# A change to a kernel

A Trainium2 kernel in raw Bass. Each change is traced through the code before it is run; then its result is given, and at the end why.

## The inputs

From the reference program:

~~~python
kernel_name = 'mk_xattn_ffn_d1_seqx_r4_3c2c3c'
~~~

The reference program's inputs, by name, type and shape:

~~~text
x: float32 [16, 256, 256]
ctx_1024: float32 [16, 256, 256]
L0_xattn_ifgate_w: float32 [16, 768]
L0_xattn_ifgate_b: float32 [16]
L0_xattn_outnorm_w: float32 [256]
L0_ffn_w1_w: float32 [1024, 256]
L0_ffn_w1_s: float32 [1024]
L0_ffn_w2_w: float32 [1024, 256]
L0_ffn_w2_s: float32 [1024]
L0_ffn_h1_w: float32 [1024, 1024]
L0_ffn_h1_s: float32 [1024]
L0_ffn_h2_w: float32 [1024, 1024]
L0_ffn_h2_s: float32 [1024]
L0_ffn_w3_w: float32 [256, 1024]
L0_ffn_w3_s: float32 [256]
~~~

## The kernel

This version passes the check below. Parts that the changes do not touch are left out, as marked.

~~~python
from contextlib import ExitStack
import numpy as np
import concourse.bass as bass
from concourse import mybir
ALU = mybir.AluOpType
ACT = mybir.ActivationFunctionType
AX = mybir.AxisListType
F32 = mybir.dt.float32
F32R = mybir.dt.float32r
BF16 = mybir.dt.bfloat16
I32 = mybir.dt.int32
P = 128
BATCH, SEQ, DIM = 16, 256, 256
HEADS, DH = 8, 32
HID = 1024
TILES = SEQ // P
CH = DIM // P
KH = HID // P
ROWGRP = P // DH
DV = DH + 1
STRIP = 32
STRIPS = P // STRIP
CAP = 15.0
# ... lines 24 to 27 left out
W = 2
PAIRS = BATCH // W
NT = W * SEQ
Q = W * TILES
BH = W * HEADS
UNIT = 1024
# ... lines 34 to 38 left out
UNITS = UNIT_W3 + KH * DIM // UNIT
COLS = UNITS * UNIT
LOADS = ((0, 2), (0, 2), (1, 2), (1, 2), (1, 1), (1, 3), (2, 4), (2, 4), (3, 2))
LAYERS = 4
GELU = 4
STAGE = 4
RAW = 4
# ... lines 46 to 54 stand in the diff
MIX_STEPS = 8 + RSQRT_STEPS + 1
GATE_STEPS = 3
SCAN_STEPS = 6
# ... lines 58 to 61 left out
def build(nc, x, x_t, ctx_tok, ctx_t, gate_w, gate_b, outnorm_w, w_cols, scales, w3_s, out):
    with ExitStack() as stack:
        def sb(name, shape, dt=F32):
            return stack.enter_context(nc.sbuf_tensor(name, shape, dt))
        def sem(name):
# ... lines 67 to 79 stand in the diff
        work = sb("work", [P, GELU, NT])
        xs = [sb(f"xs{n}", [P, Q, DIM]) for n in range(2)]
        z = sb("z", [P, Q, DIM])
        zT_buf = sb("zT", [P, CH, NT])
        ctxT_buf = sb("ctxT", [P, CH, NT])
        v_aug = sb("v_aug", [P, Q, HEADS, DV])
        rows = sb("rows", [ROWS, SEQ])
        state = sb("state", [P, W * HEADS * DV])
        num = sb("num", [P, Q * HEADS * DV])
        cols = sb("cols", [P, TILES, ROWS])
        e_cols = sb("e_cols", [P, TILES, 2, BH])
        floor = sb("floor", [P, W, TILES, HEADS])
# ... lines 92 to 98 stand in the diff
        ident_half = num[:, 672:672 + P // 2].bitcast(BF16)
        future_half = num[:, 736:736 + P // 2].bitcast(BF16)
        gw_plain = w3s_b[:].rearrange("p (c g) -> p c g", g=2 * ROW_FLOOR)
        gain_b = sb("gain_b", [P, DIM])
# ... lines 103 to 109 stand in the diff
        stats = sb("stats", [P, Q, 6])
        mv = sb("mv", [P, Q, 2])
        minus_mean = sb("minus_mean", [P, Q])
        moments = sb("moments", [P, 2, Q])
        nw = sb("nw", [P, 4, Q])
        rms = sb("rms", [P, 4, Q * HEADS])
        den = sb("den", [P, 2, Q * HEADS])
        inexact = sb("inexact", [P, UNITS])
        inexact_sum = sb("inexact_sum", [P, 1])
        general = sb("general", [1, 1], I32)
        ones = sb("ones", [P, 1])
        ps_f = stack.enter_context(nc.psum_tensor("ps_f", [P, 4, NT], F32))
        ps_a = stack.enter_context(nc.psum_tensor("ps_a", [P, 4, NT], F32))
# ... lines 123 to 128 left out
        s_gain = sem("s_gain")
        s_gw = sem("s_gw")
        s_gw_plain = sem("s_gw_plain")
# ... lines 132 to 138 stand in the diff
        s_square = sem("s_square")
        s_gained = sem("s_gained")
        s_floored = sem("s_floored")
# ... lines 142 to 173 left out
        s_ctxT = [sem(f"s_ctxT{n}") for n in range(2)]
# ... lines 175 to 179 left out
        s_xT = sem("s_xT")
        s_xT_centred = sem("s_xT_centred")
# ... lines 182 to 194 stand in the diff
        s_mall = [sem(f"s_mall{n}") for n in range(W)]
        s_colT = sem("s_colT")
# ... lines 197 to 225 left out
        s_mm = sem("s_mm")
# ... lines 227 to 236 left out
        def first(j):
            return isinstance(j, int) and j == 0
        def zT(j):
            return work[:, 0:CH] if first(j) else zT_buf[:]
        def ctxT(j):
            return work[:, CH:2 * CH] if first(j) else ctxT_buf[:]
        def moment_spread(k):
            per_token = z[:].rearrange("p q d -> p (q d)").rearrange("p (k t q) -> p k q t", k=2, q=Q)[:, k]
            return per_token.rearrange("p (o q) t -> p o q t", o=1).to_broadcast([P, CH, Q, P])
        def by_tile(a):
# ... lines 247 to 257 stand in the diff
        mixed = z[:].rearrange("p q d -> p (q d)")
        keys_part = zT_buf[0:GATE_COLS, 0, 0:SEQ]
        CENTRED = (2, 3)
        def gate_of(j):
            return ps_a[:, 3, 0:SEQ] if isinstance(j, int) and j == 1 else gate_out
        def x1_first(q):
            return ps_f[:, q, 0:DIM]
# ... lines 265 to 278 left out
        def reuse(eng, semaphore, value):
            if not (isinstance(value, int) and value <= 0):
                eng.wait_ge(semaphore, value)
        def score_tiles(b):
            return decay[:, b * HEADS * SEQ:(b + 1) * HEADS * SEQ].rearrange("p (c r n) -> p c r n", c=CH, r=ROWGRP)
        def decay_of(b, h, t):
            at = ((b * HEADS + h) * TILES + t) * P
# ... lines 286 to 288 left out
        def weights_in(eng, layer):
            eng.wait_ge(s_wgt[layer], 16 * sum(n == layer for n, _ in LOADS))
# ... lines 291 to 306 left out
        def _(sp):
            def load_z(j):
                if j > W:
                    sp.wait_ge(s_zTe, j)
                else:
                    sp.wait_ge(s_zT, j)
# ... lines 313 to 320 left out
            def load_xT(j):
                sp.wait_ge(s_farmm, j)
                sp.dma_start(zT(j), x_t[j]).then_inc(s_xT, 16)
            def load_ctxT(j):
                reuse(sp, s_qk, W * j if j > 1 else 0)
                sp.dma_start(ctxT(j), ctx_t[j]).then_inc(s_ctxT[j % 2], 16)
            def load_v(j):
                reuse(sp, s_pv, Q * j)
                reuse(sp, s_kwt, j)
                sp.dma_start(v_aug[:], ctx_tok[j]).then_inc(s_v, 16)
# ... lines 331 to 336 stand in the diff
                    reuse(sp, s_mall[b], 16 * (j - 1))
                sp.dma_start(m_rows, m_row).then_inc(s_mst, 16)
            def spread_max(j):
# ... lines 340 to 345 left out
                for b in range(W):
                    part = slice(b * HEADS, (b + 1) * HEADS)
# ... lines 348 to 364 left out
            def load_raw(n):
                if n < RAW:
                    sp.wait_ge(s_mix, MIX_STEPS * (PAIRS - 1))
# ... lines 368 to 371 left out
            sp.dma_start(gw_in, gate_w).then_inc(s_gw, 16)
# ... lines 373 to 377 left out
            sp.dma_start(gain_b[:], outnorm_w.to_broadcast([P, DIM])).then_inc(s_gain, 16)
# ... lines 379 to 381 left out
            sp.wait_ge(s_gate, 2)
            sp.dma_start(w3s_b[:], w3_s.to_broadcast([P, DIM])).then_inc(s_w3s, 16)
            load_v(1)
            keep_x1(0)
            for i in range(PAIRS):
                j, g = i + 1, i + 2
                if j < PAIRS and j > 1:
                    load_x(j)
                if g < PAIRS:
                    load_z(g)
                    load_ctxT(g)
# ... lines 393 to 398 stand in the diff
                    keep_rows(g)
                    spread_max(g)
                if i == PAIRS - 2:
                    for n in range(COMPARED_BEFORE_LAST + RAW):
                        load_raw(n)
                if i == PAIRS - 1:
# ... lines 405 to 412 left out
            sp.wait_ge(s_x1kept, 16 * PAIRS)
            sp.wait_ge(s_out, 16 * PAIRS)
            def general_path(i):
# ... lines 416 to 419 left out
                for q, u in enumerate(ORDER):
# ... lines 421 to 424 left out
                    else:
                        sp.wait_ge(s_mm, 2 * KH * g + q - 2 * STAGE + 1)
# ... lines 427 to 436 left out
        def _(pool):
            pool.memset(gb_in[:], 0.0).then_inc(s_gb0, 1)
            def load_weights(loads):
                for n in loads:
                    layer, units = LOADS[n]
                    start = sum(u for _, u in LOADS[:n]) * UNIT
                    part = slice(start, start + units * UNIT)
                    pool.dma_start(wgt[:, part], w_cols[:, part]).then_inc(s_wgt[layer], 16)
            def place_gate_weights():
                pool.wait_ge(s_gw, 16)
                pool.wait_ge(s_gw_plain, 1)
                dst = gw_plain.rearrange("p c (k e) -> p c k e", k=2)[:, :, :, HEADS:2 * HEADS]
# ... lines 449 to 469 stand in the diff
                reuse(pool, s_z2T, j)
                for b in range(W):
# ... lines 472 to 474 left out
            def first_gain():
# ... lines 476 to 478 left out
                for q, ready in enumerate((s_near_first, s_num_first, s_near, s_num)):
# ... lines 480 to 495 left out
            pool.affine_select(out=head_mask[:], in_=head_mask[:], compare_op=ALU.is_ge, fill=0.0, base=0,
                               pattern=[[0, CH], [-DH, ROWGRP], [0, DV]], channel_multiplier=1).then_inc(s_ident, 1)
            pool.wait_ge(s_ident, 7)
            pool.affine_select(out=head_mask[:], in_=head_mask[:], compare_op=ALU.is_ge, fill=0.0, base=DH - 1,
# ... lines 500 to 502 left out
            pool.tensor_copy(ident_half, ident[:]).then_inc(s_half_const, 1)
            pool.tensor_copy(future_half, future[:]).then_inc(s_half_const, 1)
# ... lines 505 to 511 stand in the diff
            load_weights((5, 6, 7, 8))
            for j in range(1, PAIRS):
                weigh_keys(j)
            def general_path(i):
                pool.sem_inc(s_alone, 1)
# ... lines 517 to 528 stand in the diff
                    act.wait_ge(s_zT_first, 1)
                    act.activation(zT(j)[:, 0], source[:, 0], ACT.Copy).then_inc(s_zTe_first, 1)
# ... lines 531 to 554 stand in the diff
                if j >= 2:
                    act.wait_ge(s_num, j)
                if j == 1:
                    act.wait_ge(s_num, 1)
                act.activation(f_row, rows[ROW_FLOOR:GATE_COLS], ACT.Exp, scale=-CAP).then_inc(s_gact, 1)
                act.wait_ge(s_gact, GATE_STEPS * j + 2)
                act.activation(f_row, f_row, ACT.Ln, bias=1.0).then_inc(s_gact, 1)
# ... lines 562 to 572 left out
            def decays(j, b):
                for n in range(CH * b, CH * (b + 1)):
                    act.wait_ge(s_mask, MASK_STEPS * j + n + 1)
                    part = decay[:, n * ROWGRP * SEQ:(n + 1) * ROWGRP * SEQ]
                    act.activation(part, part, ACT.Exp, scale=-1.0).then_inc(s_exp, 1)
            def first_decays(c):
                act.wait_ge(s_mask, 2 * c + 2)
                part = decay[:, c * ROWGRP * SEQ:(c + 1) * ROWGRP * SEQ]
                act.activation(part, part, ACT.Exp, scale=-1.0).then_inc(s_exp, 1)
            def masked_decays(bank):
                act.wait_ge(s_spread, HEADS // 2 + bank + 1)
                for h in (2 * bank, 2 * bank + 1):
                    for t in range(TILES):
                        row = ROW_G + HEADS + h
                        last = act.activation(decay_of(1, h, t), spread_out(h)[:, t * P:(t + 1) * P], ACT.Exp,
                                              scale=-1.0, bias=cols[:, t, row:row + 1])
                if bank % 2:
                    last.then_inc(s_exp, 1)
            def first_near(b, done):
                act.wait_ge(s_pv, TILES * (b + 1))
                near = value_out(0, b, 0)
                act.activation(num[:].rearrange("p (b t e) -> p b t e", b=W, t=TILES)[:, b, 0], near, ACT.Copy).then_inc(done, 1)
# ... lines 595 to 601 left out
            def take_near(j):
                dst = num[:].rearrange("p (b t e) -> p b t e", b=W, t=TILES)[:, :, 0]
                act.wait_ge(s_pv, Q * j + W)
                act.activation(dst, ps_a[:, 2:4, 0:HEADS * DV], ACT.Copy).then_inc(s_near, 1)
            def root(n, logs, v, y):
# ... lines 607 to 609 left out
                act.activation(y, logs, ACT.Exp, scale=-0.5).then_inc(s_root, 1)
            def keep_keys_part():
                act.wait_ge(s_keys_part, 1)
                act.activation(keys_part, gate_of(1)[0:GATE_COLS], ACT.Copy).then_inc(s_keys_kept, 1)
            def centre_first():
                act.wait_ge(s_mean, 1)
                for q in CENTRED:
                    act.activation(z2[:, q], x1_first(q), ACT.Identity, bias=minus_mean[:, q:q + 1]).then_inc(s_centred, 1)
            def scale_first():
                act.wait_ge(s_norm_root, 1)
                for n, q in enumerate(CENTRED):
                    act.wait_ge(s_centred, n + 1)
                    act.activation(z2[:, q], z2[:, q], ACT.Copy, scale=nw[:, 3, q:q + 1]).then_inc(s_z2_scaled, 1)
            def take_z2T(j):
                if first(j):
                    act.wait_ge(s_z2T_first, 1)
                    act.activation(z2_hi[:, 0], ps_a[:, 0], ACT.Copy).then_inc(s_z2hi_first, 1)
                    act.wait_ge(s_z2T, 1)
                    act.activation(z2_hi[:, 1], ps_a[:, 1], ACT.Copy).then_inc(s_z2hi, 1)
                    return
                act.wait_ge(s_z2T, j + 1)
                act.activation(z2_hi, ps_a[:, 0:CH], ACT.Copy).then_inc(s_z2hi, 1)
            def silu(i, m):
                bank = (turn_of(i) + 2 * m) % 4
                act.wait_ge(s_a, KH * i + m + 1)
                act.activation(work[:, m % 2], ps_f[:, bank], ACT.Silu, scale=scl[:, 0, m:m + 1]).then_inc(s_silu, 1)
            def hi_1(i, m):
                act.wait_ge(s_hf, KH * i + m + 1)
                act.activation(h_hi[0][:, m], work[:, 2 + m % 2], ACT.Copy).then_inc(s_hi1, 1)
            def gelu(i, layer, m):
                n = 2 * KH * i + KH * layer + m
                act.wait_ge(s_mm, n + 1)
                if layer == 0 and m < GELU:
                    act.wait_ge(s_lo1, KH * i + KH)
                else:
                    act.wait_ge(s_lo, n - GELU + 1)
# ... lines 646 to 653 stand in the diff
                for m in range(KH):
                    silu(i, m)
                    if m >= 1:
# ... lines 657 to 662 left out
                    for b in range(W):
                        decays(j, b)
                for m in range(KH):
# ... lines 666 to 678 stand in the diff
                    if g_stage and m == 7:
                        take_cols(g)
                if a_stage:
                    take_z2T(j)
            act.dma_start(xs[0][:, TILES:Q], x[0][:, TILES:Q]).then_inc(s_x_first[1], 16)
            act.dma_start(ctxT(0), ctx_t[0]).then_inc(s_ctxT[0], 16)
# ... lines 685 to 695 left out
            first_decays(0)
            masked_decays(0)
# ... lines 698 to 704 stand in the diff
            take_zT(1)
            root(1, rms[:, 1, 0:Q * HEADS], rms[:, 0, 0:Q * HEADS], rms[:, 3, 0:Q * HEADS])
# ... lines 707 to 722 left out
        def _(dve):
            count = {}
            def link(chain, base, ins):
                count[chain] = count.get(chain, 0) + 1
                ins.then_inc(chain, 1)
                dve.wait_ge(chain, base + count[chain])
# ... lines 729 to 746 left out
            def first_norm_stats(src):
# ... lines 748 to 754 left out
                dve.tensor_scalar(nw[:, 0, 0:Q], mv[:, :, 1], LN_EPS, None, ALU.add).then_inc(s_var, 1)
            def first_norm_apply(root, src, dst, done):
                dve.wait_ge(s_root, root + 1)
                newton(nw, Q)
                for q in range(Q):
                    dve.tensor_scalar(dst[:, q], src[:, q], mv[:, q, 0:1], nw[:, 3, q:q + 1], ALU.subtract, ALU.mult).then_inc(done, 1)
                dve.wait_ge(done, Q)
            def norm_stats(chain, j, src):
                base = NORM_STEPS * j - NORM_STEPS
# ... lines 764 to 787 left out
            def norm_1_apply(j):
                if plain(j):
                    dve.wait_ge(s_zT, j)
                norm_apply(j, xs[j], z, s_z)
            def keep_moments(j):
                reuse(dve, s_moments_out, 16 * (j - W))
                dve.tensor_copy(moments[:, 0], mv[:, :, 0])
                dve.tensor_copy(moments[:, 1], nw[:, 3, 0:Q]).then_inc(s_moments, 1)
            def norm_in_place(j):
                dve.wait_ge(s_moments_in, 16 * (j - W) + 16)
                dve.wait_ge(s_xT, 16 * (j - W) + 16)
# ... lines 799 to 817 stand in the diff
                f = f_row
                dve.tensor_tensor_scan(f, f, f, 0.0, ALU.add, ALU.max).then_inc(s_scan, 1)
            def shift_g(j):
# ... lines 821 to 823 left out
                g = rows[ROW_G:ROW_G + BH]
                dve.scalar_tensor_tensor(g, g, CAP, f, ALU.mult, ALU.add).then_inc(s_scan, 1)
# ... lines 826 to 836 left out
            def offsets(j):
# ... lines 838 to 840 left out
                dve.tensor_tensor(rows[ROW_FLOOR:GATE_COLS], f, m, ALU.subtract).then_inc(s_scan, 1)
                dve.tensor_scalar(rows[ROW_CHUNK:ROWS, 0:P], g[:, 0:P], c, None, ALU.subtract).then_inc(s_scan, 1)
                dve.tensor_scalar(rows[ROW_CHUNK:ROWS, P:SEQ], m[:, P:SEQ], -1.0, c, ALU.mult, ALU.add).then_inc(s_scan, 1)
# ... lines 844 to 853 left out
            def masks(j):
                dve.wait_ge(s_cols, j + 1)
                for b in range(W):
                    dve.wait_ge(s_mall[b], 16 * j)
                    for c in range(CH):
                        for h in range(c * ROWGRP, (c + 1) * ROWGRP):
                            for t in range(TILES):
                                part = decay_of(b, h, t)
# ... lines 862 to 884 left out
            def take_far(j):
# ... lines 886 to 888 left out
                dve.tensor_tensor(far, ps_a[:, 0:W, 0:HEADS * DV].rearrange("p b (h d) -> p b h d", d=DV), u, ALU.mult)\
                   .then_inc(s_far, 1)
            def take_num(j):
                dve.wait_ge(s_far, j + 1)
                dve.wait_ge(s_pv, Q * j + Q)
                dst = num[:].rearrange("p (b t e) -> p b t e", b=W, t=TILES)[:, :, 1]
                dve.tensor_tensor(dst, ps_a[:, 2:4, 0:HEADS * DV], state[:].rearrange("p (b n) -> p b n", b=W), ALU.add)\
# ... lines 896 to 902 stand in the diff
                far = state[:].rearrange("p (b n) -> p b n", b=W)[:, b]
                dve.tensor_tensor(dst, value_out(0, b, 1), far, ALU.add).then_inc(s_num if b else s_num_first, 1)
                dve.wait_ge(s_num if b else s_num_first, 1)
            def first_reduce(t):
# ... lines 907 to 909 left out
                link(s_lead, 0, dve.tensor_reduce(sums, squares, AX.X, ALU.add))
            def first_residual():
                dve.wait_ge(s_zT, 2)
                for q in range(Q):
                    at = slice(q * HEADS, (q + 1) * HEADS)
# ... lines 915 to 918 left out
            def keep_first_x1(half):
                dve.wait_ge(s_mixed, Q)
                dve.wait_ge(s_x1, Q)
                at = slice(half * TILES, (half + 1) * TILES)
                dve.tensor_tensor(xs[0][:, at], z[:, at], xs[0][:, at], ALU.add).then_inc(s_resid, 1 + half)
            def first_norm_2_stats():
# ... lines 925 to 931 left out
                dve.tensor_scalar(nw[:, 0, 0:Q], mv[:, :, 1], LN_EPS, None, ALU.add).then_inc(s_var, 1)
                dve.tensor_scalar(minus_mean[:], mv[:, :, 0], -1.0, None, ALU.mult).then_inc(s_mean, 1)
            def first_norm_2_apply():
                dve.wait_ge(s_root, 3)
                newton(nw, Q, s_norm_root)
                for q in range(Q):
                    if q not in CENTRED:
                        dve.tensor_scalar(z2[:, q], x1_first(q), mv[:, q, 0:1], nw[:, 3, q:q + 1], ALU.subtract, ALU.mult).then_inc(s_z2_first, 1)
            def first_divide():
# ... lines 941 to 944 left out
                dve.scalar_tensor_tensor(den[:, 0], den[:, 0], BACKEND_EPS,
                                         floor[:].rearrange("p b t h -> p (b t h)"), ALU.add, ALU.max).then_inc(s_floored, 1)
                dve.wait_ge(s_floored, 1)
                link(s_lead, 0, dve.reciprocal(den[:, 1], den[:, 0]))
            def first_mix():
                link(s_lead, 0, dve.tensor_tensor(rms[:, 2], rms[:, 2], den[:, 1], ALU.mult))
                link(s_lead, 0, dve.scalar_tensor_tensor(rms[:, 2], rms[:, 2], 1.0 / DH, den[:, 1], ALU.mult, ALU.mult))
                dve.tensor_scalar(rms[:, 0], rms[:, 2], RMS_EPS, None, ALU.add).then_inc(s_var, 1)
# ... lines 953 to 955 left out
            def mix_divide(j):
                count[s_mix] = 0
                base = MIX_STEPS * (j - 1)
# ... lines 959 to 966 left out
            def mix_square(j):
                base = MIX_STEPS * (j - 1)
# ... lines 969 to 974 left out
            def mix_rsqrt(j):
                base = MIX_STEPS * (j - 1)
# ... lines 977 to 979 left out
            def residual(j):
# ... lines 981 to 991 left out
                dve.tensor_tensor(kept, h, kept, ALU.add).then_inc(s_resid, 1)
                dve.wait_ge(s_resid, n + 3)
            def take_z2T(j):
                if first(j):
                    dve.wait_ge(s_z2hi_first, 1)
                    dve.tensor_tensor(z2_lo[:, 0], ps_a[:, 0], z2_hi[:, 0].bitcast(F32), ALU.subtract).then_inc(s_z2lo_first, 1)
                    dve.wait_ge(s_z2hi, 1)
                    dve.tensor_tensor(z2_lo[:, 1], ps_a[:, 1], z2_hi[:, 1].bitcast(F32), ALU.subtract).then_inc(s_z2lo, 1)
                    return
                dve.wait_ge(s_z2hi, j + 1)
                dve.tensor_tensor(z2_lo, ps_a[:, 0:CH], z2_hi.bitcast(F32), ALU.subtract).then_inc(s_z2lo, 1)
# ... lines 1003 to 1011 left out
            def lo_1(i, m):
                dve.wait_ge(s_hi1, KH * i + m + 1)
                dve.tensor_tensor(h_lo[0][:, m], work[:, 2 + m % 2], h_hi[0][:, m].bitcast(F32), ALU.subtract).then_inc(s_lo1, 1)
            def lo(i, layer, m):
                dve.wait_ge(s_hi, 2 * KH * i + KH * layer + m + 1)
                dve.tensor_tensor(h_lo[1 - layer][:, m], work[:, m % GELU], h_hi[1 - layer][:, m].bitcast(F32),
                                  ALU.subtract).then_inc(s_lo, 1)
            def finish(i):
                kept = resident(i)[:].rearrange("p (b t) d -> p b (t d)", b=W)
                scale = w3s_b[:].rearrange("p (o d) -> p o d", o=1).to_broadcast([P, TILES, DIM])
                if first(i):
                    dve.wait_ge(s_w3s, 16)
                for b in range(W):
                    dve.wait_ge(s_ymm, Q * i + W * TILES - W + b + 1)
                    bank = (turn_of(i) + b) % 4
                    dve.tensor_tensor(y_tmp[:, b].rearrange("p (t d) -> p t d", t=TILES),
                                      ps_f[:, bank].rearrange("p (t d) -> p t d", t=TILES), scale, ALU.mult).then_inc(s_ysc, 1)
                if isinstance(i, int):
                    dve.wait_ge(s_x1kept, 16 * i + 16)
                for b in range(W):
                    dve.wait_ge(s_ysc, W * i + b + 1)
                    dve.tensor_tensor(kept[:, b], y_tmp[:, b], kept[:, b], ALU.add).then_inc(s_y, 1)
            def decide():
                dve.wait_ge(s_inexact_all, 1)
                dve.tensor_scalar(general[:], ps_a[0:1, 0, 0:1], 0.0, None, ALU.is_gt).then_inc(s_general, 1)
            def finish_last(i):
                for q in range(Q):
                    b, t = q // TILES, q % TILES
                    at, bank = slice(t * DIM, (t + 1) * DIM), (turn_of(i) + q) % 4
# ... lines 1041 to 1052 left out
                    dve.tensor_tensor(kept, y_tmp[:, b, at], kept, ALU.add).then_inc(s_y if t else s_tail_y, 1)
# ... lines 1054 to 1062 left out
            def sum_inexact():
                dve.wait_ge(s_inexact, UNITS)
                dve.tensor_reduce(inexact_sum[:], inexact[:], AX.X, ALU.add).then_inc(s_inexact_sum, 1)
            def batch(i, a_stage, g_stage, last=False):
# ... lines 1067 to 1078 left out
                for m in range(KH):
# ... lines 1080 to 1084 left out
                    if g_stage and m == 4:
# ... lines 1086 to 1090 left out
                        take_far(j)
                    if g_stage and m == 6:
# ... lines 1093 to 1101 stand in the diff
                if a_stage:
                    mix_square(j)
                    mix_rsqrt(j)
                    residual(j)
                    norm_2_stats(j, xs[j % 2])
                for m in range(KH):
                    lo(i, 1, m)
# ... lines 1109 to 1120 stand in the diff
                    elif a_stage and not g_stage and m >= KH - COMPARED_BEFORE_LAST:
                        compare(m - KH + COMPARED_BEFORE_LAST)
# ... lines 1123 to 1130 left out
            dve.memset(rows[:], 0.0).then_inc(s_cleared, 1)
            dve.memset(state[:, 0:2 * SEQ], 0.0).then_inc(s_cleared, 1)
# ... lines 1133 to 1135 left out
            dve.tensor_scalar(gb[:], gb_in[:], 1.0 / CAP, None, ALU.mult).then_inc(s_gb, 1)
# ... lines 1137 to 1176 left out
        def _(pe):
# ... lines 1178 to 1182 left out
            def turn_z(j):
# ... lines 1184 to 1188 left out
                turn(z, ps_a[:, 0:CH], s_zT)
            def turn_first(src, ready, half_done, done):
                for q in range(Q):
                    pe.wait_ge(ready, q + 1)
                    for c in range(CH):
                        last = pe.transpose(ps_a[:, c, q * P:(q + 1) * P], src[:, q, c * P:(c + 1) * P], ident[:])
                        if q == Q - 1:
# ... lines 1196 to 1203 stand in the diff
                for c in range(CH):
                    if first(j) and base == 0:
                        pe.wait_ge(s_zTe if c else s_zTe_first, 1)
                    for b in range(W):
                        at = slice(HEADS * (1 - b), HEADS * (1 - b) + GATE_COLS)
                        last = pe.matmul(to, gw_plain[:, base + c, at], source[:, c, b * SEQ:(b + 1) * SEQ],
                                         start=(base == CH and b == 0 and c == 0), stop=(base == 0 and b == W - 1 and c == CH - 1))
                return last
            def plain_gates_keys(j):
                pe.wait_ge(s_gw_plain, 3)
                pe.wait_ge(s_ctxT[j], 16)
                if j:
                    to = gate_of(1)[0:GATE_COLS]
                    for c in range(CH):
                        for b in range(W):
                            at = slice(HEADS * (1 - b), HEADS * (1 - b) + GATE_COLS)
# ... lines 1220 to 1224 left out
            def plain_gates_normed(j):
                if not first(j):
                    pe.wait_ge(s_zTe, j + 1)
                plain_gates(j, zT(j), 0).then_inc(s_gate, 1)
# ... lines 1229 to 1251 left out
            def spread_maxima(b, h0):
                for h in (h0, h0 + 1):
                    row = b * HEADS + h
                    last = pe.matmul(spread_out(h), ident[:, row:row + 1].to_broadcast([P, P]), state[:, SEQ:2 * SEQ],
                                     start=True, stop=b == 0)
                    if b:
                        later = future_half.rearrange("p (o n) -> p o n", o=1).to_broadcast([P, TILES, P])
                        last = pe.matmul(spread_out(h).rearrange("p (o n) -> p o n", o=TILES), ident_half, later,
# ... lines 1260 to 1283 stand in the diff
                for t in range(TILES):
                    last = pe.transpose(rows_out[:, t * ROWS:(t + 1) * ROWS], rows[:, t * P:(t + 1) * P], ident[0:ROWS, 0:ROWS])
                last.then_inc(s_colT, 1)
            def scores(j, b):
                if b == 0:
                    pe.wait_ge(s_zTe, j + 1)
                    pe.wait_ge(s_cols, j + 1)
                    reuse(pe, s_z2lo, j)
                    reuse(pe, s_num, j)
# ... lines 1293 to 1296 left out
                for t in range(TILES):
                    for c in range(CH):
                        for r in range(ROWGRP):
                            d = slice(r * DH, (r + 1) * DH)
                            col = (c * TILES + t) * P
                            at = slice((b * TILES + t) * P, (b * TILES + t + 1) * P)
                            last = pe.matmul(score_out(j, b, r)[:, col:col + P], ctxT(j)[d, c, at], zT(j)[d, c, at], start=True, stop=True)
                last.then_inc(s_qk, 1)
            def make_state(j):
                pe.wait_ge(s_kwt, j + 1)
                pe.wait_ge(s_smat, SMAT_STEPS * j + (ROWGRP if first(j) else SMAT_STEPS))
                for b in range(W):
                    for h in range(HEADS):
                        strip = slice(h % ROWGRP * DH, (h % ROWGRP + 1) * DH)
# ... lines 1311 to 1313 left out
            def values_of_head(j, b, h, t):
                for n in range(STRIPS):
                    strip = slice(n * STRIP, (n + 1) * STRIP)
# ... lines 1317 to 1319 left out
            def first_values(b, part):
                pe.wait_ge(s_smat, ROWGRP * b + 2 * part + 2)
                for r in FIRST_WEIGHED[2 * part:2 * part + 2]:
                    for h in (r, r + ROWGRP):
                        for t in range(TILES):
                            if (b, part) == (0, 1):
                                for n in range(W):
                                    strip = slice(n * P // W, (n + 1) * P // W)
# ... lines 1328 to 1338 left out
            def read_state(j):
                pe.wait_ge(s_state, j + 1)
                for b in range(W):
                    at = slice((b * TILES + 1) * P, (b * TILES + 2) * P)
# ... lines 1343 to 1354 left out
            def swiglu(i, m, as_is):
# ... lines 1356 to 1361 left out
                for half, base in enumerate((UNIT_W1, UNIT_W2)):
                    if as_is and m % per == 0:
                        pe.wait_ge(*unit_landed(i - PAIRS, base + m // per))
# ... lines 1365 to 1378 left out
            def hidden(i, layer, m, ks, as_is):
# ... lines 1380 to 1382 left out
                if ks[0] == 0:
                    if as_is:
                        pe.wait_ge(*unit_landed(i - PAIRS, unit))
# ... lines 1386 to 1398 left out
                if ks[-1] == KH - 1:
                    last.then_inc(s_mm, 1)
# ... lines 1401 to 1413 left out
            def count_inexact():
                pe.wait_ge(s_inexact_sum, 1)
                pe.matmul(ps_a[0:1, 0, 0:1], inexact_sum[:], ones[:], start=True, stop=True).then_inc(s_inexact_all, 1)
            def project(i, as_is, final):
                per = UNIT // DIM
                def part(b, t, ks):
# ... lines 1420 to 1422 left out
                    for k in ks:
                        if as_is and k % per == 0:
                            pe.wait_ge(*unit_landed(i - PAIRS, UNIT_W3 + k // per))
                        pe.wait_ge(s_lo, 2 * KH * i + KH + max(k + 1, 5 + n))
                        w = columns(UNIT_W3 + k // per, k % per * DIM, DIM, as_is)
                        to = ps_f[:, bank, col:col + DIM]
# ... lines 1429 to 1569 left out
    for k, r0 in enumerate((ROW_G, ROW_FLOOR)):
# ... lines 1571 to 1583 left out
~~~

## The check

Each version is built for the chip and then run in the instruction-level simulator with its race detector on. The run must end, and the outputs must be finite and agree with the reference within bounds. A version can fail by a data race, a semaphore race, a deadlock, NaN or inf, wrong values, a read of memory that it has not written, or a refusal by the build. The simulator fills memory that was never written with NaN and refuses most reads of bytes that still belong to an earlier tile.

## Change 1, to the kernel above

~~~diff
--- before.py
+++ after.py
@@ -46,9 +46,6 @@
 ROW_G, ROW_FLOOR, ROW_CHUNK = 0, 32, 64
 ROWS = ROW_CHUNK + BH
 GATE_COLS = ROW_FLOOR + BH
-ROW_LOW = 64
-SPLIT_COLS = ROW_LOW + GATE_COLS
-SPLIT_WIDTH = SPLIT_COLS + HEADS
 COMPARED_BEFORE_LAST = 6
 RSQRT_STEPS = 11
 NORM_STEPS = 3 + RSQRT_STEPS
@@ -67,13 +64,12 @@
             return stack.enter_context(nc.semaphore(name))
         x1_kept = nc.dram_tensor("x1_kept", [PAIRS, P, Q, DIM], F32, kind="Internal").ap()
         m_rows = nc.dram_tensor("m_rows", [BH, SEQ], F32, kind="Internal").ap()
+        gate_rows = nc.dram_tensor("gate_rows", [P, P], F32, kind="Internal").ap()
         moment_rows = nc.dram_tensor("moment_rows", [2, P, Q], F32, kind="Internal").ap()
         wgt = sb("wgt", [P, COLS], F32R)
         h_hi = [sb(f"h_hi{n}", [P, KH, NT], F32R) for n in range(2)]
         h_lo = [sb(f"h_lo{n}", [P, KH, NT], F32R) for n in range(2)]
         z2_hi, z2_lo = h_hi[1][:, 0:CH], h_lo[1][:, 0:CH]
-        keys_hi, keys_lo = h_hi[0][:, 4:4 + CH], h_lo[0][:, 4:4 + CH]
-        normed_hi, normed_lo = h_hi[0][:, 6:6 + CH], h_lo[0][:, 6:6 + CH]
         decay = sb("decay", [P, BH * SEQ])
         stage = decay
         h_sq = decay[:, 0:Q * DIM]
@@ -92,7 +88,6 @@
         k_wt = num[:, 0:W * HEADS * DH].rearrange("p (b h d) -> p b h d", b=W, d=DH)
         heads = num[:].rearrange("p (n e) -> p n e", e=DV)
         gw_in = num[:, 512:512 + 3 * CH * 2 * HEADS].rearrange("p (c g) -> p c g", g=2 * HEADS)
-        gw = num[:, 608:608 + 2 * CH * 2 * HEADS].rearrange("p (c g) -> p c g", g=2 * HEADS)
         z2 = num[:, 0:Q * DIM].rearrange("p (q d) -> p q d", q=Q)
         y_tmp = num[:, 0:Q * DIM].rearrange("p (b n) -> p b n", b=W)
         w3s_b = sb("w3s_b", [P, DIM])
@@ -103,7 +98,8 @@
         ident = sb("ident", [P, P])
         future = sb("future", [P, P])
         head_mask = sb("head_mask", [P, CH, ROWGRP, DV])
-        gw_split = sb("gw_split", [P, 2 * CH, SPLIT_WIDTH], F32R)
+        gw = sb("gw", [P, 2 * CH, STRIP])
+        gates_in = sb("gates_in", [GATE_COLS, SEQ])
         scl = sb("scl", [P, 4, KH])
         gb_in = sb("gb_in", [GATE_COLS, 1])
         gb = sb("gb", [GATE_COLS, 1])
@@ -132,7 +128,6 @@
         s_spread = sem("s_spread")
         s_gw_clear = sem("s_gw_clear")
         s_gw_whole = sem("s_gw_whole")
-        s_gw_split = sem("s_gw_split")
         s_lead = sem("s_lead")
         s_x_first = [sem(f"s_x_first{n}") for n in range(W)]
         s_half_const = sem("s_half_const")
@@ -182,13 +177,10 @@
         s_z = sem("s_z")
         s_zT = sem("s_zT")
         s_zTe = sem("s_zTe")
-        s_keys_hi = sem("s_keys_hi")
-        s_keys_lo = sem("s_keys_lo")
-        s_zhi = sem("s_zhi")
-        s_zlo = sem("s_zlo")
         s_gate = sem("s_gate")
-        s_gate_low = sem("s_gate_low")
-        s_gate_sum = sem("s_gate_sum")
+        s_gate_strips = sem("s_gate_strips")
+        s_gate_out = sem("s_gate_out")
+        s_gate_in = sem("s_gate_in")
         s_gact = sem("s_gact")
         s_scan = sem("s_scan")
         s_mst = sem("s_mst")
@@ -247,11 +239,11 @@
             return a.rearrange("p c (q t) -> p c q t", q=Q)
         def plain(j):
             return j < W
-        gate_low = decay[0:GATE_COLS, Q * DIM:Q * DIM + SEQ]
-        gate_sum = decay[0:GATE_COLS, Q * DIM + SEQ:Q * DIM + 2 * SEQ]
+        gate_strips = decay[:, Q * DIM:Q * DIM + P]
         f_row = state[0:BH, 0:SEQ]
         m_row = state[0:BH, SEQ:2 * SEQ]
         gate_out = ps_a[:, 2, 0:SEQ]
+        strips_out = ps_a[:, 2, 0:P]
         rows_out = ps_a[:, 2, SEQ:SEQ + TILES * ROWS]
         FIRST_WEIGHED = (2, 3, 0, 1)
         gained = work[:, CH:2 * CH].rearrange("p c n -> p (c n)")
@@ -331,6 +323,18 @@
             def load_x(j):
                 reuse(sp, s_out, 16 * (j - 1))
                 sp.dma_start(xs[j % 2][:], x[j]).then_inc(s_xin[j % 2], 16)
+            def sort_gates(j):
+                sp.wait_ge(s_gate_strips, j - W + 1)
+                reuse(sp, s_gate_in, 16 * W * 2 * (j - W))
+                sp.dma_start(gate_rows, gate_strips).then_inc(s_gate_out, 16)
+                sp.wait_ge(s_gate_out, 16 * (j - W) + 16)
+                reuse(sp, s_gact, GATE_STEPS * (j - 1) + 1 if j > W else 0)
+                by_head = gate_rows.rearrange("(b t y) n -> b y t n", b=W, t=TILES)
+                for k, r0 in enumerate((ROW_G, ROW_FLOOR)):
+                    for b in range(W):
+                        at = slice(r0 + b * HEADS, r0 + (b + 1) * HEADS)
+                        sp.dma_start(gates_in[at].rearrange("h (t n) -> h t n", t=TILES), by_head[b, k * HEADS:(k + 1) * HEADS])\
+                          .then_inc(s_gate_in, 16)
             def keep_rows(j):
                 sp.wait_ge(s_scan, SCAN_STEPS * j + 3)
                 for b in range(W):
@@ -393,6 +397,7 @@
                     spread_moments(g)
                     load_xT(g)
                     load_v(g)
+                    sort_gates(g)
                 if j < PAIRS:
                     keep_x1(j)
                 if g < PAIRS:
@@ -449,21 +454,11 @@
                 src = gw_in.rearrange("p c (k g) -> p c k g", k=2)
                 pool.tensor_copy(dst[:, 0:CH], src[:, 0:CH]).then_inc(s_gw_plain, 1)
                 pool.tensor_tensor(dst[:, CH:2 * CH], src[:, CH:2 * CH], src[:, 2 * CH:3 * CH], ALU.add).then_inc(s_gw_plain, 1)
-            def split_gate_weights():
-                pool.memset(gw_split[:].bitcast(F32), 0.0).then_inc(s_gw_clear, 1)
-                pool.tensor_copy(gw[:, 0:CH], gw_in[:, 0:CH]).then_inc(s_gw_whole, 1)
-                pool.tensor_tensor(gw[:, CH:2 * CH], gw_in[:, CH:2 * CH], gw_in[:, 2 * CH:3 * CH], ALU.add).then_inc(s_gw_whole, 1)
-                pool.wait_ge(s_gw_whole, 2)
+            def place_sorted_gate_weights():
+                pool.memset(gw[:], 0.0).then_inc(s_gw_clear, 1)
                 pool.wait_ge(s_gw_clear, 1)
-                for k, r0 in enumerate((ROW_G, ROW_FLOOR)):
-                    at = slice(HEADS + r0, 2 * HEADS + r0)
-                    pool.tensor_copy(gw_split[:, :, at], gw[:, :, k * HEADS:(k + 1) * HEADS]).then_inc(s_gw_split, 1)
-                pool.wait_ge(s_gw_split, 2)
-                for k, r0 in enumerate((ROW_G, ROW_FLOOR)):
-                    at = slice(HEADS + r0, 2 * HEADS + r0)
-                    low = slice(ROW_LOW + HEADS + r0, ROW_LOW + 2 * HEADS + r0)
-                    pool.tensor_tensor(gw_split[:, :, low], gw[:, :, k * HEADS:(k + 1) * HEADS], gw_split[:, :, at].bitcast(F32),
-                                       ALU.subtract).then_inc(s_gw_split, 1)
+                pool.tensor_copy(gw[:, 0:CH, 0:2 * HEADS], gw_in[:, 0:CH]).then_inc(s_gw_whole, 1)
+                pool.tensor_tensor(gw[:, CH:2 * CH, 0:2 * HEADS], gw_in[:, CH:2 * CH], gw_in[:, 2 * CH:3 * CH], ALU.add).then_inc(s_gw_whole, 1)
             def weigh_keys(j):
                 pool.wait_ge(s_ecols, j + 1)
                 pool.wait_ge(s_v, 16 * j + 16)
@@ -505,7 +500,7 @@
             load_weights((0, 1, 2, 3))
             weigh_keys(0)
             load_weights((4,))
-            split_gate_weights()
+            place_sorted_gate_weights()
             pool.wait_ge(s_gain, 16)
             pool.tensor_scalar(gain_b[:], gain_b[:], 1.0, None, ALU.add).then_inc(s_gain, 1)
             first_gain()
@@ -517,12 +512,6 @@
             if_general(pool, general_path)
         @block.scalar
         def _(act):
-            def split_keys(j):
-                act.wait_ge(s_ctxT[j % 2], 16 * (j // 2) + 16)
-                reuse(act, s_gate, j)
-                if j >= 2:
-                    act.wait_ge(s_mm, 2 * KH * (j - 2) + KH)
-                act.activation(keys_hi, ctxT(j), ACT.Copy).then_inc(s_keys_hi, 1)
             def take_zT(j):
                 source = ps_a[:, 0:CH]
                 if first(j):
@@ -531,24 +520,17 @@
                     act.wait_ge(s_zT, 1)
                     act.activation(zT(j)[:, 1], source[:, 1], ACT.Copy).then_inc(s_zTe, 1)
                     return
-                if plain(j):
-                    act.wait_ge(s_zT, j + 1)
-                    act.activation(zT(j), source, ACT.Copy).then_inc(s_zTe, 1)
-                    return
-                act.wait_ge(s_zTe, j + 1)
-                reuse(act, s_gate, j)
-                if j >= 2:
-                    act.wait_ge(s_mm, 2 * KH * (j - 2) + KH)
-                act.activation(normed_hi, zT(j), ACT.Copy).then_inc(s_zhi, 1)
-            def take_gate_low(j):
+                act.wait_ge(s_zT, j + 1)
+                act.activation(zT(j), source, ACT.Copy).then_inc(s_zTe, 1)
+            def take_gate_strips(j):
                 act.wait_ge(s_gate, j + 1)
-                act.activation(gate_low, gate_out[ROW_LOW:SPLIT_COLS], ACT.Copy).then_inc(s_gate_low, 1)
+                act.activation(gate_strips, strips_out, ACT.Copy).then_inc(s_gate_strips, 1)
             def soft_cap(j):
                 if plain(j):
                     act.wait_ge(s_gate, j + 1)
                 else:
-                    act.wait_ge(s_gate_sum, j - W + 1)
-                act.activation(rows[0:GATE_COLS], gate_of(j)[0:GATE_COLS] if plain(j) else gate_sum, ACT.Tanh, bias=gb[:], scale=1.0 / CAP).then_inc(s_gact, 1)
+                    act.wait_ge(s_gate_in, 16 * W * 2 * (j - W + 1))
+                act.activation(rows[0:GATE_COLS], gate_of(j)[0:GATE_COLS] if plain(j) else gates_in[:], ACT.Tanh, bias=gb[:], scale=1.0 / CAP).then_inc(s_gact, 1)
             def softplus(j):
                 act.preload_act_table_set("natural_log_exp_and_others")
                 act.wait_ge(s_gact, GATE_STEPS * j + 1)
@@ -646,8 +628,6 @@
                 act.activation(work[:, m % GELU], ps_f[:, (turn_of(i) + m) % 4], ACT.Gelu,
                                scale=scl[:, 2 + layer, m:m + 1]).then_inc(s_gelu, 1)
                 act.wait_ge(s_gelu, n + 1)
-                if layer == 1 and m == 4 and isinstance(i, int) and i + 2 < PAIRS:
-                    act.wait_ge(s_gate, i + 3)
                 act.activation(h_hi[1 - layer][:, m], work[:, m % GELU], ACT.Copy).then_inc(s_hi, 1)
             def batch(i, a_stage, g_stage):
                 j, g = i + 1, i + 2
@@ -666,13 +646,10 @@
                     gelu(i, 0, m)
                     if a_stage and m == 5:
                         take_near(j)
-                if g_stage:
-                    split_keys(g)
-                    take_zT(g)
                 for m in range(KH):
                     gelu(i, 1, m)
                     if g_stage and m == 2:
-                        take_gate_low(g)
+                        take_gate_strips(g)
                     if g_stage and m == 3:
                         soft_cap(g)
                         softplus(g)
@@ -698,7 +675,7 @@
             first_decays(1)
             for bank in range(1, HEADS // 2):
                 masked_decays(bank)
-            act.wait_ge(s_gw_split, 4)
+            act.wait_ge(s_gw_whole, 2)
             first_near(0, s_near_first)
             first_near(1, s_near)
             first_num_square()
@@ -799,19 +776,10 @@
                 dve.tensor_tensor(by_tile(zT(j)), by_tile(zT(j)), moment_spread(0), ALU.subtract).then_inc(s_xT_centred, 1)
                 dve.wait_ge(s_xT_centred, j - W + 1)
                 dve.tensor_tensor(by_tile(zT(j)), by_tile(zT(j)), moment_spread(1), ALU.mult).then_inc(s_zTe, 1)
-            def split_keys_low(j):
-                dve.wait_ge(s_keys_hi, j - W + 1)
-                dve.tensor_tensor(keys_lo, ctxT(j), keys_hi.bitcast(F32), ALU.subtract).then_inc(s_keys_lo, 1)
-            def split_normed_low(j):
-                dve.wait_ge(s_zhi, j - W + 1)
-                dve.tensor_tensor(normed_lo, zT(j), normed_hi.bitcast(F32), ALU.subtract).then_inc(s_zlo, 1)
             def norm_2_stats(j, src):
                 norm_stats(s_norm2, j, src)
             def norm_2_apply(j, src):
                 norm_apply(j, src, z2, s_z2)
-            def add_gate_low(j):
-                dve.wait_ge(s_gate_low, j - W + 1)
-                dve.tensor_tensor(gate_sum, gate_out[0:GATE_COLS], gate_low, ALU.add).then_inc(s_gate_sum, 1)
             def scan_f(j):
                 dve.wait_ge(s_gact, GATE_STEPS * j + GATE_STEPS)
                 n = SCAN_STEPS * j
@@ -896,7 +864,7 @@
                    .then_inc(s_num, 1)
             def first_num(b):
                 if b == 0:
-                    dve.wait_ge(s_gw_split, 4)
+                    dve.wait_ge(s_gw_whole, 2)
                 dve.wait_ge(s_far, 1)
                 dve.wait_ge(s_pv, TILES * (b + 1))
                 dst = num[:].rearrange("p (b t e) -> p b t e", b=W, t=TILES)[:, b, 1]
@@ -1093,9 +1061,6 @@
                         norm_in_place(g)
                     if a_stage and m == 7:
                         take_num(j)
-                        if g_stage:
-                            split_keys_low(g)
-                            split_normed_low(g)
                         mix_divide(j)
                     if last:
                         compare(COMPARED_BEFORE_LAST + m)
@@ -1109,12 +1074,10 @@
                     if a_stage and m == 1:
                         norm_rsqrt(s_norm2, j)
                         norm_2_apply(j, xs[j % 2])
-                    if g_stage and m == 2:
-                        add_gate_low(g)
-                    if g_stage and m == 3:
+                    if g_stage and m == 1:
                         scan_f(g)
                         shift_g(g)
-                    if g_stage and m == 4:
+                    if g_stage and m == 2:
                         scan_m(g)
                     if last:
                         compare(COMPARED_BEFORE_LAST + KH + m)
@@ -1196,8 +1159,6 @@
                             last.then_inc(done if c else half_done, 1)
             def turn_z2(j):
                 pe.wait_ge(s_z2, j)
-                if isinstance(j, int) and 0 < j < PAIRS - 1:
-                    pe.wait_ge(s_zhi, j)
                 turn(z2, ps_a[:, 0:CH], s_z2T)
             def plain_gates(j, source, base):
                 to = gate_of(j)[0:GATE_COLS]
@@ -1260,24 +1221,16 @@
                                          start=False, stop=True)
                 last.then_inc(s_spread, 1)
             def gates(j):
-                pe.wait_ge(s_gw_split, 4)
-                pe.wait_ge(s_keys_lo, j - W + 1)
+                pe.wait_ge(s_gw_whole, 2)
+                pe.wait_ge(s_ctxT[j % 2], 16 * (j // 2) + 16)
                 pe.wait_ge(s_zTe, j + 1)
                 pe.wait_ge(s_num, j)
-                to = gate_out[0:SPLIT_COLS]
-                for b in range(W):
-                    at = slice(HEADS * (1 - b), HEADS * (1 - b) + SPLIT_COLS)
+                for base, source in ((CH, ctxT(j)), (0, zT(j))):
                     for c in range(CH):
-                        for part in (keys_hi, keys_lo):
-                            pe.matmul(to, gw_split[:, CH + c, at], part[:, c, b * SEQ:(b + 1) * SEQ],
-                                      start=(b == 0 and c == 0 and part is keys_hi), stop=False)
-                pe.wait_ge(s_zlo, j - W + 1)
-                for b in range(W):
-                    at = slice(HEADS * (1 - b), HEADS * (1 - b) + SPLIT_COLS)
-                    for c in range(CH):
-                        for part in (normed_hi, normed_lo):
-                            last = pe.matmul(to, gw_split[:, c, at], part[:, c, b * SEQ:(b + 1) * SEQ], start=False,
-                                             stop=(b == W - 1 and c == CH - 1 and part is normed_lo))
+                        for n in range(STRIPS):
+                            strip = slice(n * STRIP, (n + 1) * STRIP)
+                            last = pe.matmul(strips_out[strip], gw[:, base + c], source[:, c, n * P:(n + 1) * P],
+                                             start=(base == CH and c == 0), stop=(base == 0 and c == CH - 1))
                 last.then_inc(s_gate, 1)
             def turn_rows(j):
                 pe.wait_ge(s_scan, SCAN_STEPS * j + SCAN_STEPS)
~~~

### Trace

1. Hunks in order.
 - Constants: ROW_LOW, SPLIT_COLS and SPLIT_WIDTH go.
 - DRAM `gate_rows` [128,128] is new. The keys/normed hi/lo views of `h_hi[0]`/`h_lo[0]` go.
 - `gw` moves from a view of `num` to its own [128,4,32] tensor. `gates_in` [48,256] is new. `gw_split` goes.
 - Semaphores: s_gw_split, s_keys_hi/lo, s_zhi/zlo, s_gate_low and s_gate_sum go. s_gate_strips, s_gate_out and s_gate_in come.
 - `gate_strips` is `decay[:, 1024:1152]`. `strips_out` is `ps_a[:, 2, 0:128]`.
 - SP: `sort_gates(g)` is added after `load_v(g)`.
 - Pool: `place_sorted_gate_weights` replaces the splitting.
 - ACT: the splits go, `take_gate_strips` comes, `soft_cap` reads `gates_in[:]`, and a wait in `gelu` goes.
 - DVE: the low halves and `add_gate_low` go; the scans move to m 1 and m 2.
 - PE: `gates` is rewritten; `turn_z2` loses its s_zhi wait.

2. Space. `gw_split` held 4*120*4 = 1920 bytes per partition. The new tensors hold 4*32*4 = 512 and 256*4 = 1024, so the total falls by 384 bytes.

3. Gate weights. Pool clears `gw`, waits s_gw_clear 1, then writes columns 0:16 of the four chunks and raises s_gw_whole to 2. Columns 16:32 stay zero. `gates` waits `s_gw_whole, 2`. Could `num` be overwritten while `gw_in` (`num[:, 512:608]`) is still being read? `first_near` on ACT and `first_num` on DVE now follow `wait_ge(s_gw_whole, 2)`, and both reads of `gw_in` carry those increments. Closed.

4. PE `gates`, with j=2. Each matmul has lhsT [128,32], rhs [128,128] and output 32 partitions by 128 columns at strips 0, 32, 64, 96, all fp32. Does a start in one strip destroy another's partial sum? The Trainium skill's PSUM page says first_mm clears bits over the bank times the written 32-partition quadrants. Each strip is one quadrant and starts once, at base=CH, c=0. Three accumulations follow in each. The bits of `rows_out` in the same bank may be cleared, but its data survives. No loss.

5. Order around bank 2. `wait_ge(s_num, 2)` means `take_num(1)` has finished reading banks 2 and 3, after s_pv reached Q*1+Q. The earlier `rows_out` contents pass through `take_cols`, and `scores` waits `s_cols`, earlier on PE. The sources: s_ctxT[0] ≥ 32 for j=2, and s_zTe ≥ 3, which `norm_in_place(2)` raises after its last write. Reloading ctxT waits `s_qk`, raised by a later PE matmul; matmuls complete in program order. That closes the source buffers.

6. Removed waits. `turn_z2` lost s_zhi j, and that semaphore announced a copy into `h_hi[0]`. `turn_z2` writes banks 0 and 1 after s_z2 j, which follows `take_far` and `take_num` on DVE. `gelu` at layer 1, m=4 waited s_gate because it overwrote the split keys in `h_hi[0][:, 4:]`; those views no longer exist. Neither removal opens an access visible in the printed lines.

7. `gate_strips`. ACT writes `decay[:, 1024:1152]` after s_gate 3. The preceding value matmuls that read decay are covered by s_pv → s_num → `gates`. `h_sq` ends at column 1024, so the two do not overlap. The next writer is the DMA in `spread_max`, which SP issues after the s_gate_out wait in `sort_gates`, so behind the finished DMA out of the strips; the masks follow it through s_mall. Ordered both ways.

8. `sort_gates` counts. j=2: s_gate_strips ≥ 1; no s_gate_in wait; s_gate_out ≥ 16; no s_gact wait; then four DMAs make s_gate_in 64. `soft_cap(2)` waits 16*2*2*1 = 64. j=3: s_gate_strips 2, s_gate_in 64, s_gate_out 32, s_gact 3*2+1 = 7 (the tanh of pair 2), then s_gate_in 128. j=7: s_gate_in ≥ 320 before, 384 after. Every wait on a DMA semaphore asks for the full sum of what has been issued, and the next batch of s_gate_in increments is behind s_gact, so no DMA wait is met by foreign increments.

9. Deadlock. DVE now blocks at layer 1, m=1 in `scan_f(g)` for s_gact, raised after ACT's `gelu(i, 1, 3)`. With i=0, gelu at m=3 has n=11 and needs s_lo ≥ 8; DVE has already issued layer 1's lo(0) and lo(1), raising it to 10. `norm_2_apply`, which PE's `turn_z2` needs, also precedes `scan_f` at m=1. SP sits in `sort_gates` until ACT passes m=2, and the wait just before it is `load_v`'s s_pv for pair j, older than these gates. `keep_x1(j)` comes after and feeds `finish(j)`. PE's call sites are left out, so the cycle check covers printed waits only; none closes a cycle.

10. Layout. `gate_rows` rows are (b t y) with y of 32, and strip n holds token tile n = 2b+t. `by_head[b, 0:8]` gives the eight g rows and `by_head[b, 8:16]` the eight floor rows, each [8,2,128]. The destination slices match in shape, and the tokens land at t*128. Values in the copied rows are right.

11. Which rows of `gates_in` are written? r0=0: b=0 gives 0:8, b=1 gives 8:16. r0=32: b=0 gives 32:40, b=1 gives 40:48. The tensor has GATE_COLS = 32+16 = 48 rows. Rows 16:32 have no writer. Could something else fill them? `gates_in` is a name born in this diff, so a memset of it would be an added line; the added lines hold only `pool.memset(gw[:], 0.0)`. The DVE memset covers `rows`, a different tensor.

12. Are those rows read? `act.activation(rows[0:GATE_COLS], ... gates_in[:], ACT.Tanh, ...)` for j ≥ 2 takes all 48 partitions. In the old version `gate_sum` had all 48 rows written, since the zero columns of `gw_split` produced zeros there. The zero columns 16:32 of the new `gw` reach only strip rows y 16:32, which `by_head` never picks. So at j=2 ACT reads 16 partitions by 256 columns that hold the NaN fill; if that read were let through, it would write tanh of it into `rows[16:32]`, destroying the zeros from the initial memset. `turn_rows` then feeds all of `rows` to the PE transpose, so that NaN would travel further.

13. Weighing. Slots, counts and order hold on the printed lines. The unwritten rows are certain on every schedule and met first at `soft_cap(2)`, in the first batch with a g stage. The first event is the read of memory never written; NaN in `rows` would follow only if that read were let through. Forecast: the run stops, or is failed, at that Tanh reading `gates_in[16:32]`.

Verdict before the run: it reads memory that it has not written, or goes out of bounds (chance of passing: 5 in 100).

### Result

The version read memory that it had not written, or went out of bounds.

~~~text
RuntimeError: Attempt to read data for sbuf tensor gates_in (id: 31) accessed memory that's partially uninitialized
~~~

## Trying a fix

Steps 11 and 12 found this fault. The message's `gates_in` is the [48, 256] tensor whose rows 16:32 have no writer, which makes it "partially uninitialized" when `soft_cap(2)` reads it. A repair by a clear must give those rows finite values before both the four copies and the Tanh.

~~~diff
--- before.py
+++ after.py
@@ -457,5 +457,6 @@
             def place_sorted_gate_weights():
                 pool.memset(gw[:], 0.0).then_inc(s_gw_clear, 1)
-                pool.wait_ge(s_gw_clear, 1)
+                pool.memset(gates_in[:], 0.0).then_inc(s_gw_clear, 1)
+                pool.wait_ge(s_gw_clear, 2)
                 pool.tensor_copy(gw[:, 0:CH, 0:2 * HEADS], gw_in[:, 0:CH]).then_inc(s_gw_whole, 1)
                 pool.tensor_tensor(gw[:, CH:2 * CH, 0:2 * HEADS], gw_in[:, CH:2 * CH], gw_in[:, 2 * CH:3 * CH], ALU.add).then_inc(s_gw_whole, 1)
~~~

Pool clears all 48 rows and waits `s_gw_clear` 2 before it raises `s_gw_whole`. PE's `gates` waits that, so the order runs through `s_gate` and `s_gate_strips` to SP's copies, then through `s_gate_in` to the Tanh. Rows 16:32 stay zero. No space is added. A left-out use of `s_gw_clear`, or a later race or deadlock that the early stop hid, is the remaining risk; the printed waits show neither. Chance of passing: 83 in 100.

The patched version passed the check.

The run confirms that the check passes with all 48 rows of `gates_in` cleared; the patched version was not run on a chip. The patch cures the fault and keeps the change. It gives up little: the copies into `gw` now also wait for this clear. "before both the four copies and the Tanh" asks too much: rows 16:32 need a value only before the Tanh, and only a clear that also covers rows the copies write, as this one of the whole tensor does, has to precede the copies.

## Why change 1 failed

The rule comes from the check: a version can fail by a read of memory that it has not written. For this Tanh it covers all that the instruction reads, whether or not its result is used later.

The message names the tensor and not the instruction; `soft_cap` from pair 2 on is the only printed reader of it, and the printed DMAs only write it. The earlier kernel was protected because it read `gate_sum`, whose 48 rows were all written from `gate_out[0:GATE_COLS]`.

Whether a chip would be harmed is not settled. Rows 16:32 would hold stale bytes and put their Tanh into `rows[16:32]`, which `turn_rows` transposes. Printed uses such as `ROW_G + HEADS + h` stay below row 16, but some users of `cols` are left out.

The trace in hindsight. Steps 11 and 12 decided it, and their account of the rows holds.

Step 3 is false in "both reads of `gw_in` carry those increments": `place_gate_weights` also reads `gw_in`, in two instructions that raise `s_gw_plain` instead, and its call site is left out.

Step 9 is false in "the wait just before it is `load_v`'s s_pv": `load_v` next issues `reuse(sp, s_kwt, j)`, so the last wait before `sort_gates(2)` is s_kwt ≥ 2. Its deadlock check also rested on left-out PE call sites.

Step 12 is false in "destroying the zeros from the initial memset": `soft_cap(0)` and `soft_cap(1)` had already rewritten `rows[0:GATE_COLS]`.

Step 5's "closes the source buffers" traced only the ctxT reload; reloading zT waits `s_farmm`, whose increment is left out.

The counts 384 bytes, 64, 128, 320 and n=11 recount correctly. The patched version's pass supports the strip layout and semaphore counts in the simulator only.

To carry over. When a full-tile result is replaced by a buffer filled in slices, list the rows that the slices write and compare them with the rows that the consumer reads, the gaps between groups included.
